# A change to a kernel

A Trainium2 kernel in raw Bass for eight cores. Each change is traced through the code before it is run; then its result is given, and at the end why.

## The inputs

From the reference program:

~~~python
kernel_name = 'mk_sandwich_d1_jaxref_1024_6fd208'
def setup_inputs(seed: int = 0):
    np.random.seed(seed)
    _w = jnp.asarray
    def _L0_attn_setup():
        import jax, jax.numpy as jnp
        import numpy as np
        _DENSE_LOCAL_W = 32
        _DYADIC = [48, 64, 96, 128, 192, 256, 384, 512, 768, 1024, 1536]
        OFFSETS = sorted(set(range(_DENSE_LOCAL_W + 1)) | set(_DYADIC))
        B, N, D, H = (2, 4096, 1024, 16)
        HD = D // H
        NEG = -1e+30
        def _shift(t, o):
            if o == 0:
                return t
            n = t.shape[2]
            return jnp.pad(t, ((0, 0), (0, 0), (o, 0), (0, 0)))[:, :, :n]
        key = jax.random.key(seed)
        ks = jax.random.split(key, 9)
        alphas = jnp.linspace(0.2, 2.0, H)
        delta = jnp.log1p(jnp.asarray(OFFSETS, dtype=jnp.float32))
        pos_bias = -delta[:, None] * alphas[None, :]
        return {'x': jax.random.normal(ks[0], (B, N, D), jnp.float32), 'qkv_w': jax.random.normal(ks[1], (3 * D, D), jnp.float32) * 0.02, 'qkv_b': jax.random.normal(ks[2], (3 * D,), jnp.float32) * 0.01, 'out_w': jax.random.normal(ks[3], (D, D), jnp.float32) * 0.02, 'out_b': jnp.zeros((D,), jnp.float32), 'gate_w': jax.random.normal(ks[4], (D, D), jnp.float32) * 0.02, 'gate_b': jnp.zeros((D,), jnp.float32), 'pos_bias': pos_bias, 'scale_embed': jax.random.normal(ks[5], (len(OFFSETS), HD), jnp.float32) * 0.02, 'if_gain': 1.0 + jax.random.normal(ks[6], (H,), jnp.float32) * 0.05}
    _L0_attn_in = _L0_attn_setup()
    def _L0_ffn_setup():
        import jax, jax.numpy as jnp
        import numpy as np
        OUT_FEATURES = 512
        IN_FEATURES = 512
        def _unfold_tt(G1, G2):
            W = jnp.einsum('abcd,cefg->abefdg', G1, G2)
            return W.reshape(OUT_FEATURES, IN_FEATURES)
        key = jax.random.key(seed)
        ks = jax.random.split(key, 5)
        std = np.sqrt(2.0 / IN_FEATURES).astype(np.float32)
        x = jax.random.normal(ks[0], (8, 4096, 2 * IN_FEATURES), dtype=jnp.float32)
        G1_R = jax.random.uniform(ks[1], (1, 32, 4, 32), jnp.float32, -std, std)
        G2_R = jax.random.uniform(ks[2], (4, 16, 1, 16), jnp.float32, -std, std)
        G1_I = jax.random.uniform(ks[3], (1, 32, 4, 32), jnp.float32, -std, std)
        G2_I = jax.random.uniform(ks[4], (4, 16, 1, 16), jnp.float32, -std, std)
        bias_real = jnp.zeros((OUT_FEATURES,), jnp.float32)
        bias_imag = jnp.zeros((OUT_FEATURES,), jnp.float32)
        return {'x': x, 'G1_R': G1_R, 'G2_R': G2_R, 'G1_I': G1_I, 'G2_I': G2_I, 'bias_real': bias_real, 'bias_imag': bias_imag}
    _L0_ffn_in = _L0_ffn_setup()
    _d = {
        "L0_attn_x": _L0_attn_in["x"],
        "L0_attn_qkv_w": _L0_attn_in["qkv_w"],
        "L0_attn_qkv_b": _L0_attn_in["qkv_b"],
        "L0_attn_out_w": _L0_attn_in["out_w"],
        "L0_attn_out_b": _L0_attn_in["out_b"],
        "L0_attn_gate_w": _L0_attn_in["gate_w"],
        "L0_attn_gate_b": _L0_attn_in["gate_b"],
        "L0_attn_pos_bias": _L0_attn_in["pos_bias"],
        "L0_attn_scale_embed": _L0_attn_in["scale_embed"],
        "L0_attn_if_gain": _L0_attn_in["if_gain"],
        "L0_ffn_G1_R": _L0_ffn_in["G1_R"],
        "L0_ffn_G2_R": _L0_ffn_in["G2_R"],
        "L0_ffn_G1_I": _L0_ffn_in["G1_I"],
        "L0_ffn_G2_I": _L0_ffn_in["G2_I"],
        "L0_ffn_bias_real": _L0_ffn_in["bias_real"],
        "L0_ffn_bias_imag": _L0_ffn_in["bias_imag"],
    }
    _x0 = _d["L0_attn_x"]
    _d["L0_attn_x"] = jax.random.normal(jax.random.fold_in(jax.random.key(seed), 1), (2, 8192, 1024), dtype=_x0.dtype)
    del _x0
    return _d
~~~

## The kernel

This version passes the check below.

~~~python
import contextlib
from collections import defaultdict
import numpy as np
import concourse.bass as bass
import concourse.mybir as mybir
from concourse.bass_utils import run_bass_kernel_spmd
F32 = mybir.dt.float32
F16 = mybir.dt.float16
AF = mybir.ActivationFunctionType
ALU = mybir.AluOpType
AX = mybir.AxisListType
B, N, D, H, HD = 2, 8192, 1024, 16, 64
TOK, HALO, TOT = 2048, 1536, 3584
NG = TOT // 512
NQ = TOK // 128
NU = 16
DENSE = list(range(33))
DYAD = [48, 64, 96, 128, 192, 256, 384, 512, 768, 1024, 1536]
OIDX = {o: i for i, o in enumerate(DENSE + DYAD)}
SLOT_OFF = [32 - s for s in range(33)] + [48] + \
           [256, 192, 128, 64] + [1536, 1024, 512] + [384, 96] + [768]
NS = len(SLOT_OFF)
CGROUPS = [(34, 4, 40, 2), (38, 3, 0, 16), (41, 2, 36, 9), (43, 1, 24, 1)]
LRUN, CRUN = 49, 47
WK = 112
ROW = H * WK
SKEW = ROW + 16
PIMG = 128 * 29696
NEG = -30000.0
CC = 48 + 128 + NS
ENGINES = ("sync", "tensor", "vector", "scalar", "gpsimd")
class Queues:
    def __init__(self):
        self.q = {e: [] for e in ENGINES}
        self.count = defaultdict(int)
    def op(self, eng, fn, *waits, done=True):
        tok = None
        if done:
            self.count[eng] += 1
            tok = (eng, self.count[eng])
        self.q[eng].append((fn, waits, tok, 1))
        return tok
    def dma(self, eng, slot, out, in_, *waits):
        self.count[slot] += 16
        tok = (slot, self.count[slot])
        self.q[eng].append((lambda e: e.dma_start(out=out, in_=in_), waits, tok, 16))
        return tok
    def emit(self, nc, stack):
        sems = {s: stack.enter_context(nc.semaphore("s_" + s)) for s in self.count}
        with nc.Block() as block:
            for eng in ENGINES:
                def body(e, ops=self.q[eng]):
                    seen = {}
                    for fn, waits, tok, amount in ops:
                        for w in waits:
                            if w is not None and seen.get(w[0], 0) < w[1]:
                                e.wait_ge(sems[w[0]], w[1])
                                seen[w[0]] = w[1]
                        if fn is None:
                            continue
                        ins = fn(e)
                        if tok is not None:
                            ins.then_inc(sems[tok[0]], amount)
                on_engine(block, eng)(body)
def on_engine(block, eng):
    return {"sync": block.sync, "tensor": block.tensor, "vector": block.vector,
            "scalar": block.scalar, "gpsimd": block.gpsimd}[eng]
def sv(h, off, *dims, p0=0, np_=128):
    pitch = h.shape[1]
    return bass.AP(h, p0 * pitch + off, [[pitch, np_]] + [list(d) for d in dims])
def build_program():
    nc = bass.Bass("TRN2", target_bir_lowering=False)
    t = {}
    def din(name, shape, dtype=F32):
        t[name] = nc.dram_tensor(name, shape, dtype, kind="ExternalInput")
    def dint(name, shape, dtype=F16):
        t[name] = nc.dram_tensor(name, shape, dtype, kind="Internal")
    din("xs", [TOT, D])
    for w in ("wk", "wq", "wg"):
        din(w, [4, 128, 2048])
    din("wv", [2, 128, 4096])
    din("wo", [128, 8192])
    din("consts", [128, CC])
    din("ob2", [2, D]); din("fb2", [2, D])
    din("pbm", [NU, 128, H * NS], F16)
    din("g1", [2, 4, 128, 128]); din("g2", [2, 128, 64])
    t["out"] = nc.dram_tensor("out", [TOK, D], F32, kind="ExternalOutput")
    dint("vimg", [TOT * D])
    dint("simg", [NQ * 128 * SKEW + 1024])
    dint("cimg", [NU * 128 * ROW + 1024])
    dint("plimg", [PIMG])
    dint("pcimg", [PIMG])
    dint("wbimg", [128 * 8192])
    es = contextlib.ExitStack()
    qs_ = Queues()
    op, dma = qs_.op, qs_.dma
    def sb(name, cols, dtype=F16):
        return es.enter_context(nc.sbuf_tensor(name, [128, cols], dtype))
    rk = sb("rk", 8 * TOT)
    rq = sb("rq", 8 * TOK)
    ry = sb("ry", 5 * 4096)
    rw0, rw1, rw2 = sb("rw0", 8192), sb("rw1", 8192), sb("rw2", 8192)
    rx = sb("rx", 3 * 1024, F32)
    rt = sb("rt", 2 * 1024)
    rv = sb("rv", 2 * 1024)
    rs = sb("rs", 2 * ROW)
    idb = sb("idb", 128)
    seb = sb("seb", NS)
    sel = sb("sel", 128)
    cst = sb("cst", CC, F32)
    zt = sb("zt", 1024)
    stt_ = sb("stt", 96, F32)
    smx = sb("smx", 48, F32)
    ps = es.enter_context(nc.psum_tensor("ps", [128, 4096], F32))
    ph = ps.bitcast(F16)
    kbc, qbc, gbc, vbc, hifg = (cst[:, 8 * i:8 * i + 8] for i in range(5))
    epsc = stt_[:, 95:96]
    bank = [None] * 8
    cl = dma("scalar", "cl", cst[:], t["consts"].ap())
    z0 = op("gpsimd", lambda e: e.memset(zt[:], 0.0))
    eps = op("vector", lambda e: e.memset(epsc, 1e-5))
    op("scalar", lambda e: e.activation(stt_[:, 94:95], epsc, AF.Sqrt), eps)
    def constants():
        op("vector", lambda e: e.tensor_copy(idb[:], cst[:, 48:176]), cl)
        op("vector", lambda e: e.tensor_scalar(seb[:], cst[:, 176:176 + NS], 8.0, None, ALU.mult))
        op("vector", lambda e: e.tensor_scalar(qbc, qbc, 0.125, None, ALU.mult))
        op("vector", lambda e: e.tensor_scalar(gbc, gbc, 0.5, None, ALU.mult))
        return op("vector", lambda e: e.tensor_scalar(hifg, hifg, 0.5, None, ALU.mult))
    xtok, xfree = {}, {}
    XB = [rx[:, i * 1024:(i + 1) * 1024] for i in range(3)] + [rv.bitcast(F32)[:, 0:1024]]
    XB += [rw1.bitcast(F32)[:, i * 1024:(i + 1) * 1024] for i in range(4)]
    def xr(tt):
        return XB[tt] if tt < 8 else XB[tt % 4]
    def x_load(tt):
        if tt < NG * 4:
            i = tt if tt < 8 else tt % 4
            xtok[tt] = dma("sync", f"xa{i}", xr(tt),
                           bass.AP(t["xs"], tt * 128 * D, [[D, 128], [1, D]]), xfree.get(tt))
    wkt, wqt, gts = {}, {}, []
    for i in range(8):
        x_load(i)
    def w_load(dst, name, n, *waits):
        c = 8192 // n
        return {i: dma("gpsimd", f"{name}{i}", dst[:, i * c:(i + 1) * c], t[name].ap()[i], *waits) for i in range(n)}
    def w_part(dst, name, i, *waits):
        return dma("gpsimd", f"{name}{i}", dst[:, i * 2048:(i + 1) * 2048], t[name].ap()[i], *waits)
    rqf = rq.bitcast(F32)
    GOFF = [oc * 1024 + 256 for oc in (5, 4)]
    wkt[0] = w_part(rw0, "wk", 0, xtok[0])
    wkt[1] = w_part(rw0, "wk", 1, xtok[2])
    wkt[2] = w_part(rw0, "wk", 2)
    wkt[3] = w_part(rw0, "wk", 3)
    def g_load(ri, *waits):
        gts.append((dma("gpsimd", f"ga{ri}", sv(rqf, GOFF[ri], [128, 4], [1, 128]),
                        bass.AP(t["g1"], ri * 4 * 128 * 128, [[128, 128], [128 * 128, 4], [1, 128]]), *waits),
                    dma("gpsimd", f"gb{ri}", sv(rqf, GOFF[ri] + 512, [1, 64]), t["g2"].ap()[ri])))
    for ri in range(2):
        g_load(ri)
    zeros = []
    for name in ("plimg", "pcimg"):
        o = 0
        while o < PIMG:
            n = min(128 * 4096, PIMG - o) // 128
            zeros.append((name, o, n))
            o += 128 * n
    zl = [None]
    def zero_fill(tok):
        if zeros:
            name, o, n = zeros.pop(0)
            src = sv(zt, 0, [0, n // 1024], [1, 1024])
            zl[0] = dma("scalar", "zero", bass.AP(t[name], o, [[n, 128], [1, n]]), src, z0, tok)
    AOFF, TOFF = 7 * 1024 + 256, 6 * 1024 + 256
    acc, tmp = sv(rqf, AOFF, [1, 512]), sv(rqf, TOFF, [1, 512])
    accw, tmpw = sv(rqf, AOFF, [16, 32], [1, 16]), sv(rqf, TOFF, [16, 32], [1, 16])
    W16 = [sv(rq, 2 * o + 1024, [1, 512]) for o in (AOFF, TOFF)]
    wst = {"tok": None, "free": [None, None], "n": 0}
    def w_step(k):
        ri, ic = k // 4, k % 4
        go, tk = GOFF[ri], wst["tok"]
        for c in range(4):
            a = sv(rqf, go + ic * 128 + c * 32, [1, 32], [0, 16])
            b = sv(rqf, go + 512 + c * 16, [0, 32], [1, 16])
            dst = accw if c == 0 else tmpw
            tk = op("gpsimd", lambda e, o_=dst, a_=a, b_=b: e.tensor_tensor(o_, a_, b_, ALU.mult), *gts[ri], tk)
            if c:
                tk = op("gpsimd", lambda e: e.tensor_tensor(acc, acc, tmp, ALU.add), tk)
        outs = [(1.0, [(ic, 0), (4 + ic, 1)])] if ri == 0 else \
               [(1.0, [(ic, 1)]), (-1.0, [(4 + ic, 0)])]
        last = tk
        for sign, places in outs:
            i = wst["n"] % 2
            wst["n"] += 1
            tk = op("gpsimd", lambda e, g=sign, w=W16[i]: e.tensor_scalar(w, acc, g, 0.0, ALU.mult, ALU.add),
                    last, wst["free"][i])
            for icg, oh in places:
                wst["free"][i] = dma("gpsimd", f"wb{i}", bass.AP(
                    t["wbimg"], icg * 1024 + oh * 512, [[8192, 128], [1, 512]]), W16[i], tk)
        wst["tok"] = tk
    y1t_tok, y1t_free = {}, [None, None]
    y1tok = {}
    trfree = [None]
    ysl = [(rw2, 0), (rw2, 4096)] + [(ry, i * 4096) for i in range(5)]
    def stats(src0, src1, base, *waits):
        st = [stt_[:, base:base + 6], stt_[:, base + 6:base + 12]]
        op("vector", lambda e: e.bn_stats(st[0], src0), *waits, done=False)
        b1 = op("vector", lambda e: e.bn_stats(st[1], src1))
        a = op("vector", lambda e: e.bn_aggr(stt_[:, base + 12:base + 14], stt_[:, base:base + 12]), b1)
        return a
    def ln_1(tt):
        x = xr(tt)
        base = (tt % 2) * 16
        a = stats(x[:, 0:512], x[:, 512:1024], base, xtok[tt])
        return op("scalar", lambda e: e.activation(stt_[:, base + 14:base + 15], stt_[:, base + 13:base + 14],
                                                   AF.Sqrt, bias=epsc), a, y1t_tok.get(tt - 2))
    def ln_2(tt, sq):
        x = xr(tt)
        y = rt[:, (tt % 2) * 1024:(tt % 2 + 1) * 1024]
        base = (tt % 2) * 16
        rstd, nmr, mean = (stt_[:, base + k:base + k + 1] for k in (14, 15, 12))
        r = op("vector", lambda e: e.reciprocal(rstd, rstd), sq)
        m = op("vector", lambda e: e.tensor_scalar(nmr, mean, rstd, -1.0, ALU.mult, ALU.mult), r)
        n = op("scalar", lambda e: e.activation(y, x, AF.Identity, bias=nmr, scale=rstd), m, y1t_free[tt % 2])
        y1t_tok[tt] = n
        nxt = tt + 8 if tt < 4 else tt + 4
        if nxt >= 8 and not 4 <= tt < 8:
            xfree[nxt] = n
            x_load(nxt)
    def ln_3(tt):
        g = tt // 4
        y = rt[:, (tt % 2) * 1024:(tt % 2 + 1) * 1024]
        for c in range(8):
            tp = op("tensor", lambda e, c=c: e.transpose(ph[:, 3 * 1024 + c * 128:3 * 1024 + (c + 1) * 128],
                                                         y[:, c * 128:(c + 1) * 128], idb[:]),
                    y1t_tok[tt], trfree[0], cc, done=(c == 7))
        y1t_free[tt % 2] = tp
        yt, yo = ysl[g]
        dst = sv(yt, yo + (tt % 4) * 128, [512, 8], [1, 128])
        src = sv(ph, 3 * 1024, [128, 8], [1, 128])
        trfree[0] = op("vector", lambda e: e.tensor_copy(dst, src), tp)
        y1tok[tt] = trfree[0]
    pjn, pjbanks = [0], [3]
    kev, qev = {}, {}
    vst = [None, None]
    vtok = {}
    def pj_bank():
        b = pjn[0] % pjbanks[0]
        pjn[0] += 1
        return b
    def fm_chunk(w, wt, g, oc, evict):
        b = pj_bank()
        yt, yo = ysl[g]
        for ic in range(8):
            wof = (oc // 2) * 2048 + ic * 256 + (oc % 2) * 128
            mm = op("tensor", lambda e, ic=ic, wof=wof: e.matmul(
                ps[:, b * 512:(b + 1) * 512], w[:, wof:wof + 128],
                yt[:, yo + ic * 512:yo + (ic + 1) * 512], start=(ic == 0), stop=(ic == 7)),
                wt[oc // 2], bank[b], *(y1tok[4 * g + j] for j in range(4)), done=(ic == 7))
        bank[b] = evict(ps[:, b * 512:(b + 1) * 512], mm)
        return mm
    def k_chunk(g, oc):
        def ev(src, mm):
            kev[g, oc] = op("scalar", lambda e: e.activation(
                rk[:, oc * TOT + g * 512:oc * TOT + (g + 1) * 512], src, AF.Identity, bias=kbc[:, oc:oc + 1]), mm, cc)
            return kev[g, oc]
        return fm_chunk(rw0, wkt, g, oc, ev)
    def q_chunk(g, oc):
        def ev(src, mm):
            qev[g, oc] = op("scalar", lambda e: e.activation(
                rq[:, oc * TOK + (g - 3) * 512:oc * TOK + (g - 2) * 512], src, AF.Identity,
                bias=qbc[:, oc:oc + 1], scale=0.125), mm, cc, *((wst["tok"], *wst["free"]) if g >= 4 else ()))
            return qev[g, oc]
        return fm_chunk(rw1, wqt, g, oc, ev)
    def v_chunk(tt, half, eng):
        g, s = tt // 4, tt % 2
        b = pj_bank()
        src = ps[:, b * 512:(b + 1) * 512]
        for ic in range(8):
            yt, yo = ysl[g]
            yo += ic * 512 + (tt % 4) * 128
            mm = op("tensor", lambda e, ic=ic, yo=yo: e.matmul(
                src, yt[:, yo:yo + 128], rw0[:, half * 4096 + ic * 512:half * 4096 + (ic + 1) * 512],
                start=(ic == 0), stop=(ic == 7)), wvt[half], bank[b], y1tok[tt], done=(ic == 7))
        dst = rv[:, s * 1024 + half * 512:s * 1024 + (half + 1) * 512]
        if eng == "scalar":
            bank[b] = op("scalar", lambda e: e.copy(dst, src), mm, vst[s])
        else:
            bank[b] = op("vector", lambda e: e.tensor_copy(dst, src), mm, vst[s])
        vtok[tt, half] = bank[b]
        if half == 1:
            vst[s] = dma("scalar", f"v{s}", bass.AP(t["vimg"], tt * 128 * D, [[D, 128], [1, D]]),
                         rv[:, s * 1024:(s + 1) * 1024], vtok[tt, 0], vtok[tt, 1])
            vdone[tt] = vst[s]
        return mm
    vdone, wvt = {}, {}
    qkn, rsn = [0], [0]
    rsfree = [None, None]
    sdone, cdone = {}, {}
    rstok = {}
    def qk_pair():
        b = 4 + 2 * (qkn[0] % 2)
        qkn[0] += 1
        return b
    def evict(eng, dst, src, *waits):
        if eng == "scalar":
            return op("scalar", lambda e: e.copy(dst, src), *waits)
        return op(eng, lambda e: e.tensor_copy(dst, src), *waits)
    def s_chunk(b, slot, c8, eng, mm):
        dst = sv(rs, slot * ROW + c8 * 8, [16, WK], [2, 4], [1, 2])
        src = sv(ps, b * 512, [1, WK], [WK, 4], [512, 2])
        bank[b] = bank[b + 1] = evict(eng, dst, src, mm, rsfree[slot])
        return bank[b]
    def local_chunk(qt, c8, eng):
        slot = (rsn[0] // 2) % 2
        rsn[0] += 1
        b = qk_pair()
        g = 3 + qt // 4
        n0 = qt * 128
        for hpl in range(4):
            hp = 4 * c8 + hpl
            for hb in range(2):
                for r in range(2):
                    mm = op("tensor", lambda e, hp=hp, hpl=hpl, hb=hb, r=r: e.matmul(
                        ps[hb * 64:(hb + 1) * 64, (b + r) * 512 + hpl * WK:(b + r) * 512 + (hpl + 1) * WK],
                        rq[r * 64:(r + 1) * 64, hp * TOK + n0 + hb * 64:hp * TOK + n0 + hb * 64 + 64],
                        rk[r * 64:(r + 1) * 64, hp * TOT + HALO + n0 + hb * 64 - 48:
                           hp * TOT + HALO + n0 + hb * 64 + 64],
                        start=True, stop=True, tile_position=(r * 64, hb * 64)),
                        bank[b], bank[b + 1], kev[g, hp], qev[g, hp], done=(hpl == 3 and hb == 1 and r == 1))
        rstok[c8] = s_chunk(b, slot, c8, eng, mm)
        if c8 == 1:
            for hb in range(2):
                rsfree[slot] = dma("sync", f"s{slot}",
                                   bass.AP(t["simg"], (qt * 128 + hb * 64) * SKEW, [[ROW, 64], [1, ROW]]),
                                   rs[hb * 64:(hb + 1) * 64, slot * ROW:(slot + 1) * ROW], rstok[0], rstok[1])
            sdone[qt] = rsfree[slot]
    sq = {}
    for i in range(6):
        if i < 5:
            sq[i] = ln_1(i)
        if i == 1:
            cc = constants()
        if 1 <= i < 5:
            ln_2(i - 1, sq[i - 1])
        if i >= 2:
            ln_3(i - 2)
    work = []
    for g in range(NG):
        work += [(k_chunk, g, oc) for oc in range(8)]
        if g >= 3:
            work += [(q_chunk, g, oc) for oc in range(8)]
    qk = []
    for n, (chunk, g, oc) in enumerate(work):
        tt = 4 + n // 2
        if n % 2 == 0:
            if n and tt - 1 < NG * 4:
                ln_3(tt - 1)
            if tt < NG * 4:
                ln_2(tt, sq[tt])
        elif tt + 1 < NG * 4:
            sq[tt + 1] = ln_1(tt + 1)
        mm = chunk(g, oc)
        if n % 4 == 3:
            k = n // 4
            if 1 <= k < 5:
                wqt[k - 1] = w_part(rw1, "wq", k - 1, mm, y1t_tok[3 + k])
            if k < 8:
                w_step(k)
            if k >= 6:
                zero_fill(mm)
        if chunk is k_chunk:
            lastk = mm
        elif oc == 7:
            qk += [(qt, c8) for qt in range((g - 3) * 4, (g - 2) * 4) for c8 in range(2)]
        if n % 2 == 1 and qk:
            local_chunk(*qk.pop(0), "vector")
    lastq = mm
    assert not zeros
    vst[0] = vst[1] = y1t_tok[NG * 4 - 1]
    wvt.update(w_load(rw0, "wv", 2, lastk))
    wgt = {}
    LB = [rw1[:, i * 784:(i + 1) * 784] for i in range(2)]
    CB = [rw1[:, 1568 + i * 752:1568 + (i + 1) * 752] for i in range(2)]
    PM = [rw1[:, 3072 + i * 704:3072 + (i + 1) * 704] for i in range(2)]
    PP = [rw1[:, 4480 + i * 704:4480 + (i + 1) * 704] for i in range(2)]
    QS = [rw1[:, 5888 + i * 704:5888 + (i + 1) * 704] for i in range(3)] + \
         [rt[:, i * 704:(i + 1) * 704] for i in range(2)] + [rx.bitcast(F16)[:, 4864:4864 + 704]]
    TB = [rx[:, i * 704:(i + 1) * 704] for i in range(2)]
    TH = [rx[:, 2048 + i * 512:2048 + (i + 1) * 512] for i in range(2)]
    NQS = len(QS)
    qsfree = [lastq] * NQS
    qstok = {}
    s1done, pdone, scat = {}, {}, {}
    gath = {}
    def coarse_qk(u, c8):
        slot = (rsn[0] // 2) % 2
        rsn[0] += 1
        b = qk_pair()
        for hpl in range(4):
            hp = 4 * c8 + hpl
            for k in range(2):
                for r in range(2):
                    mm = op("tensor", lambda e, hp=hp, hpl=hpl, k=k, r=r: e.matmul(
                        ps[k * 64:(k + 1) * 64, (b + r) * 512 + hpl * WK:(b + r) * 512 + (hpl + 1) * WK],
                        sv(rq, hp * TOK + 2 * u + k, [32, 64], p0=r * 64, np_=64),
                        sv(rk, hp * TOT + 2 * u + k, [32, WK], p0=r * 64, np_=64),
                        start=True, stop=True, tile_position=(r * 64, k * 64)),
                        bank[b], bank[b + 1], kev[6, 7], qev[6, 7], done=(hpl == 3 and k == 1 and r == 1))
        rstok[c8] = s_chunk(b, slot, c8, "scalar", mm)
        if c8 == 1:
            rsfree[slot] = dma("scalar", f"s{slot}", bass.AP(t["cimg"], u * 128 * ROW, [[ROW, 128], [1, ROW]]),
                               rs[:, slot * ROW:(slot + 1) * ROW], rstok[0], rstok[1])
            cdone[u] = rsfree[slot]
        return mm
    def coarse_qs(u):
        b = qk_pair()
        for hp in range(8):
            for k in range(2):
                for r in range(2):
                    mm = op("tensor", lambda e, hp=hp, k=k, r=r: e.matmul(
                        ps[k * 64:(k + 1) * 64, (b + r) * 512 + hp * NS:(b + r) * 512 + (hp + 1) * NS],
                        sv(rq, hp * TOK + 2 * u + k, [32, 64], p0=r * 64, np_=64),
                        seb[r * 64:(r + 1) * 64, :], start=True, stop=True, tile_position=(r * 64, k * 64)),
                        bank[b], bank[b + 1], cc, done=(hp == 7 and k == 1 and r == 1))
        s = u % NQS
        dst = sv(QS[s].tensor, QS[s].offset, [NS, 2], [2 * NS, 8], [1, NS])
        src = sv(ps, b * 512, [512, 2], [NS, 8], [1, NS])
        bank[b] = bank[b + 1] = qstok[u] = evict("scalar", dst, src, mm, qsfree[s])
        return mm
    def gather(v):
        s, eng, sm = v % 2, *(("gpsimd", v % 2) if v < NU - 1 else ("sync", 2))
        for k in range(2):
            gl = dma(eng, f"gl{sm}",
                     sv(rw1, s * 784, [1, 16 * LRUN], p0=k * 64, np_=64),
                     bass.AP(t["simg"], (2 * v + k) * SKEW, [[32 * SKEW, 64], [1, 16 * LRUN]]),
                     *(sdone[q] for q in range(NQ)), s1done.get(v - 2), lastq)
        for k in range(2):
            gc = dma(eng, f"gc{sm}",
                     sv(rw1, 1568 + s * 752, [1, 16 * CRUN], p0=k * 64, np_=64),
                     bass.AP(t["cimg"], (2 * v + k) * 64 * ROW, [[SKEW, 64], [1, 16 * CRUN]]),
                     cdone[v], s1done.get(v - 2))
        gp = dma(eng, f"gp{sm}", PM[s], t["pbm"].ap()[v], s1done.get(v - 2), lastq)
        gath[v] = (gl, gc, gp)
    mxd, Zd, rzd = (smx[:, 16 * i:16 * i + 16] for i in range(3))
    expt, dif = {}, {}
    def softmax_a(v):
        s = v % 2
        L, C, T, Q = LB[s], CB[s], TB[s], QS[v % NQS]
        T3 = T.rearrange("p (h s) -> p h s", h=16)
        gl, gc, gp = gath[v]
        def logits(slot0, n, src, first):
            o_ = sv(rx, T.offset + slot0, [NS, 16], [1, n])
            q_ = sv(Q.tensor, Q.offset + slot0, [NS, 16], [1, n])
            return op("vector", lambda e: e.scalar_tensor_tensor(o_, q_, 1.0, src, ALU.add, ALU.mult),
                      *first)
        w = (gl, gc, qstok[v], pdone.get(v - 2))
        logits(0, 33, sv(rw1, L.offset + 16 * 16, [1, 16], [16, 33]), w)
        logits(33, 1, sv(rw1, L.offset, [1, 16], [16, 1]), ())
        for s0, n, p0, st in CGROUPS:
            a = logits(s0, n, sv(rw1, C.offset + p0 * 16, [1, 16], [st * 16, n]), ())
        qsfree[v % NQS] = a
        s1done[v] = op("vector", lambda e: e.tensor_tensor(T, T, PM[s], ALU.add), a, gp)
        m = op("vector", lambda e: e.tensor_reduce(mxd, T3, AX.X, ALU.max), s1done[v])
        mb = sv(smx, 0, [1, 16], [0, NS])
        d = op("vector", lambda e: e.tensor_tensor(T3, T3, mb, ALU.subtract), m)
        dif[v] = d
    def softmax_e(v):
        T = TB[v % 2]
        expt[v] = op("scalar", lambda e: e.activation(T, T, AF.Exp), dif[v])
    def softmax_b(v):
        P_, T = PP[v % 2], TB[v % 2]
        T3 = T.rearrange("p (h s) -> p h s", h=16)
        z = op("vector", lambda e: e.tensor_reduce(Zd, T3, AX.X, ALU.add), expt[v])
        rz = op("vector", lambda e: e.reciprocal(rzd, Zd), z)
        po = P_.rearrange("p (s h) -> p s h", h=16)
        ti = sv(rx, T.offset, [1, NS], [NS, 16])
        rb = sv(smx, 32, [0, NS], [1, 16])
        pdone[v] = op("vector", lambda e: e.tensor_tensor(po, ti, rb, ALU.mult), rz, scat.get(v - 2))
    def scatter(v):
        P_ = PP[v % 2]
        sem = f"sc{v % 2}"
        for k in range(2):
            c = 2 * v + k
            dma("sync", sem, bass.AP(t["plimg"], c * SKEW + 256, [[32 * SKEW, 64], [1, 528]]),
                P_[k * 64:(k + 1) * 64, 0:528], pdone[v], zl[0])
            dma("sync", sem, bass.AP(t["plimg"], c * SKEW, [[32 * SKEW, 64], [1, 16]]),
                P_[k * 64:(k + 1) * 64, 528:544])
        for s0, n, p0, st in CGROUPS:
            scat[v] = dma("sync", sem,
                          bass.AP(t["pcimg"], v * 128 * SKEW + p0 * 16, [[SKEW, 128], [st * 16, n], [1, 16]]),
                          P_[:, s0 * 16:(s0 + n) * 16].rearrange("p (s h) -> p s h", h=16))
    CF = 0
    RB = [(rq, 11776), (rq, 8192), (rq, 9984), (rk, 16384), (rk, 16384 + ROW)]
    PHB = [(rk, 16384 + 2 * ROW), (rq, 13568)]
    VB = [(rk, 16384 + 3 * ROW + i * 2048) for i in range(3)] + [(rw1, i * 2048) for i in range(3)]
    PT = [rv, rs]
    prfree, vbfree, ptfree, phfree = [()] * 5, [()] * 6, [None] * 2, {}
    raw, vld, pcp, ptt = {}, {}, {}, {}
    def r_of(U):
        return U % 5 if U < NU else 3 + U % 2
    def ph_of(U):
        return U % 2 if U < NU else 0
    def v_of(U):
        return U % 6 if U < NU else (U - NU) % 3
    def raw_load(U, *waits):
        s, kind, idx = r_of(U), "cl"[U // NU], U % NU
        img = t["plimg"] if kind == "l" else t["pcimg"]
        rows, n = (64, ROW) if U < 5 else (32, 1280)
        for p0 in range(0, 128, rows):
            k0 = 512 if p0 % 64 else 0
            raw[U] = dma("sync", f"bp{s}", sv(RB[s][0], RB[s][1] + k0, [1, n], p0=p0, np_=rows),
                         bass.AP(img, (idx * 128 + p0 // 64 * 64) * SKEW + p0 % 64 * ROW + k0, [[ROW, rows], [1, n]]),
                         *prfree[s], *waits)
    def v_load(U):
        s, kind, idx = v_of(U), "cl"[U // NU], U % NU
        for half in range(2):
            if kind == "l":
                src = bass.AP(t["vimg"], (HALO + idx * 128 + half * 64 - 48) * D, [[D, WK], [1, D]])
            else:
                src = bass.AP(t["vimg"], (2 * idx + half) * D, [[32 * D, WK], [1, D]])
            vld[U] = dma("sync", f"bv{s}", sv(VB[s][0], VB[s][1] + half * 1024, [1, 1024], np_=WK), src, *vbfree[s],
                         *(vdone[tt] for tt in range(NG * 4)))
    def p_sort(U, hh, eng):
        (h, o), (hr, o_r), r = PHB[ph_of(U)], RB[r_of(U)], r_of(U)
        dst = sv(h, o + hh * 8 * WK, [WK, 8], [1, WK])
        src = sv(hr, o_r + hh * 8, [1, 8], [16, WK])
        pcp[U, hh] = evict(eng, dst, src, raw[U], phfree.get((ph_of(U), hh), lastqk))
        if hh == 1:
            prfree[r] = (pcp[U, 0], pcp[U, 1])
    def p_turn(U, hh, b, eng):
        hd, o = PHB[ph_of(U)]
        for h in range(8):
            tp = op("tensor", lambda e, h=h: e.transpose(
                bass.AP(ph, b * 1024 + h * 128, [[8192, WK], [1, 128]]),
                sv(hd, o + (hh * 8 + h) * WK, [1, WK]), idb[:]), pcp[U, hh], bank[b], done=(h == 7))
        phfree[ph_of(U), hh] = tp
        bank[b] = ptt[U, hh] = evict(eng, PT[U % 2][0:WK, hh * 1024:(hh + 1) * 1024],
                                     bass.AP(ph, b * 1024, [[8192, WK], [1, 1024]]), tp, ptfree[U % 2])
    def pv_unit(U, b):
        s = v_of(U)
        vh, vo = VB[s]
        if U >= NU:
            for q in range(2):
                op("tensor", lambda e, q=q: e.matmul(
                    sv(ps, (b + q) * 512, [128, 4], [1, 32], [32, 4]), idb[:],
                    sv(rk, CF + 4 * q * TOK + 4 * (U - NU), [TOK, 4], [64, 32], [1, 4]), start=True, stop=False),
                    cpart[NU - 1], bank[b], bank[b + 1], done=False)
        for half in range(2):
            for hp in range(8):
                for r in range(2):
                    h = 2 * hp + r
                    mm = op("tensor", lambda e, h=h, hp=hp, r=r, half=half: e.matmul(
                        ps[r * 64:(r + 1) * 64, b * 512 + hp * 128 + half * 64:b * 512 + hp * 128 + half * 64 + 64],
                        sv(vh, vo + half * 1024 + h * 64, [1, 64], np_=WK),
                        PT[U % 2][0:WK, h * 128 + half * 64:h * 128 + half * 64 + 64],
                        start=(U < NU), stop=(U < NU or (half == 1 and hp % 4 == 3)), tile_position=(0, r * 64)),
                        ptt[U, 0], ptt[U, 1], vld[U], bank[b], bank[b + 1], done=(hp == 7 and r == 1))
        vbfree[s], ptfree[U % 2] = (mm,), mm
        return mm
    def class_turn(U):
        b = qk_pair()
        p_turn(U, 0, b, "scalar")
        p_turn(U, 1, b + 1, "scalar")
    def class_sort(U):
        p_sort(U, 0, "vector")
        p_sort(U, 1, "vector")
    cpart = {}
    def class_pv(u):
        b = qk_pair()
        mm = pv_unit(u, b)
        src = sv(ps, b * 512, [128, 8], [1, 128])
        dst = sv(rk, CF + u * 128, [TOK, 8], [1, 128])
        bv = sv(cst, 24, [1, 8], [0, 128])
        cpart[u] = bank[b] = bank[b + 1] = op(
            "vector", lambda e: e.tensor_tensor(dst, src, bv, ALU.add), mm, lastqk)
    gslot = {3: 0, 4: 1, 5: 2, 6: 3}
    gtok, thfree, gn = {}, [None, None], [0]
    def g_chunk(g, oc):
        s = gn[0] % 2
        gn[0] += 1
        def ev(src, mm):
            th = op("scalar", lambda e: e.activation(TH[s], src, AF.Tanh, bias=gbc[:, oc:oc + 1], scale=0.5),
                    mm, thfree[s])
            dst = ry[:, gslot[g] * 4096 + oc * 512:gslot[g] * 4096 + (oc + 1) * 512]
            gtok[g, oc] = thfree[s] = op("gpsimd", lambda e: e.tensor_scalar(
                dst, TH[s], hifg[:, oc:oc + 1], hifg[:, oc:oc + 1], ALU.mult, ALU.add), th, gfree[g])
            return th
        return fm_chunk(rw2, wgt, g, oc, ev)
    XS = [rqf[:, 4096 + i * 1024:4096 + (i + 1) * 1024] for i in range(4)]
    obr, fbr = rt[:, 0:1024], rt[:, 1024:2048]
    brt = []
    bias = [(k, i) for i in range(2) for k in (range(-1, 3) if i == 0 else range(3))]
    def bias_step():
        if not bias:
            return
        k, i = bias.pop(0)
        hi = rs[0:2, 2048:3072]
        bs = (rx[0:2, 0:1024], rw1.bitcast(F32)[0:2, 3072:4096])
        dst = (obr, fbr)[i]
        a = brt[-1] if brt else None
        if k < 0:
            for j, nm in enumerate(("ob2", "fb2")):
                bld[j] = dma("gpsimd", f"br{j}", bs[j], t[nm].ap(), pdone[NU - 1])
            bld[2] = op("gpsimd", lambda e: e.memset(rt[:], 0.0), rsfree[0], rsfree[1], qsfree[3], qsfree[4])
            a = op("gpsimd", lambda e: e.memset(sel[:], 0.0), bld[2])
            a = op("gpsimd", lambda e: e.memset(sel[0:2, :], 1.0), a)
        elif k == 0:
            a = op("gpsimd", lambda e: e.tensor_copy(hi, bs[i]), bld[i], a)
        elif k == 1:
            a = op("vector", lambda e: e.tensor_tensor(dst[0:2, :], bs[i], hi, ALU.subtract), a, bld[2])
        else:
            a = op("gpsimd", lambda e: e.tensor_copy(dst[0:1, :], hi[0:1, :]), a)
        brt.append(a)
    bld = {}
    gfree = {}
    lastqk = None
    wbl = wol = None
    gwork = [(g, oc) for g in range(3, NG) for oc in range(8)]
    def g_next(n):
        for _ in range(n):
            if gwork:
                g, oc = gwork.pop(0)
                mm = g_chunk(g, oc)
                if oc == 7:
                    gfree[g + 1] = mm
    wbig, wo_ = rw0, rq
    vwork = [(tt, half) for tt in range(NG * 4) for half in range(2)]
    bank_v, y01free = [None], []
    def v_next(n):
        for _ in range(n):
            if vwork:
                tt, half = vwork.pop(0)
                mm = v_chunk(tt, half, "scalar")
                if (tt, half) == (7, 1):
                    y01free.append(mm)
                if (tt, half) == (11, 1):
                    gfree[3] = mm
                bank_v[0] = mm
    while qk:
        local_chunk(*qk.pop(0), "vector")
        v_next(1)
    NB = 33
    for s in range(NB):
        if s < 16:
            coarse_qk(s, 0)
            v_next(1)
            coarse_qk(s, 1)
            v_next(1)
        if s < 16:
            if s >= 2:
                softmax_a(s - 2)
                softmax_e(s - 2)
            lastqk = coarse_qs(s)
            if s >= 2:
                v_next(1)
            if s in (4, 6, 8, 10):
                wgt[s // 2 - 2] = w_part(rw2, "wg", s // 2 - 2, *y01free)
        elif s == 16:
            v_next(len(vwork))
            gather(15)
            prfree = [(lastqk,)] * 5
            vbfree[0:3] = [(lastqk,)] * 3
            thfree[0] = thfree[1] = qsfree[5]
            ptfree[0], ptfree[1] = vst[0], rsfree[0]
            op("scalar", None, vst[0], vst[1], rsfree[0], rsfree[1], done=False)
            op("vector", None, vst[0], vst[1], rsfree[0], rsfree[1], done=False)
            for u in range(5):
                raw_load(u, scat[u])
            softmax_b(13)
            scatter(13)
            for u in range(3):
                v_load(u)
            g_next(3)
            softmax_a(14)
            g_next(2)
            softmax_e(14)
            class_sort(0)
            class_turn(0)
            softmax_b(14)
            scatter(14)
            class_sort(1)
            g_next(3)
            softmax_a(15)
        else:
            w = s - 17
            U = {12: 16, 13: 17, 15: 18}.get(w, w + 5 if w < 11 else None)
            if U is not None:
                raw_load(U, *((scat[U],) if U < NU else (scat[v] for v in range(NU))))
            g_next(2 - w % 2)
            class_turn(w + 1)
            class_sort(w + 2)
            class_pv(w)
            if w == 0:
                softmax_e(15)
                softmax_b(15)
                scatter(15)
                vbfree[3:6] = [(scat[NU - 2], scat[NU - 1], pdone[NU - 1])] * 3
                for u in range(3, 6):
                    v_load(u)
            U = {12: 16, 13: 17, 14: 18}.get(w, w + 6 if w < 10 else None)
            if U is not None:
                v_load(U)
            if w >= 2:
                bias_step()
            if 1 <= w < 9:
                i = w - 1
                wol = dma("gpsimd", "wol", wo_[:, i * 1024:(i + 1) * 1024],
                          bass.AP(t["wo"], i * 1024, [[8192, 128], [1, 1024]]), lastqk)
            if 12 < w < 15:
                i = w - 13
                wbl = dma("gpsimd", "wbl", wbig[:, i * 4096:(i + 1) * 4096],
                          bass.AP(t["wbimg"], i * 4096, [[8192, 128], [1, 4096]]),
                          bank_v[0], wst["free"][0], wst["free"][1])
        if 0 < s < 16:
            gather(s - 1)
        if s < 16 and s - 3 in range(NU):
            softmax_b(s - 3)
            scatter(s - 3)
    while bias:
        bias_step()
    smlast = pdone[NU - 1]
    FO = [rx[:, i * 1024:(i + 1) * 1024] for i in range(2)]
    GA = [rw1[:, (2 + i) * 1024:(3 + i) * 1024] for i in range(2)]
    X2 = [rw1[:, (4 + i) * 1024:(5 + i) * 1024] for i in range(2)]
    XT = [rw1[:, (6 + i) * 1024:(7 + i) * 1024] for i in range(2)]
    xsl, xsfree = {}, [pcp[12, 1]] + [pcp[15, 1]] + [phfree[1, 1]] * 2
    odone = []
    pvm, gat, opm, x1t, c1t, x2t, x2f, ffm, aggt, xtt = ({} for _ in range(10))
    def sc(i, n=1):
        return stt_[:, i:i + n]
    def x_again(tt):
        if tt < NQ:
            xsl[tt] = dma("sync", f"xs{tt % 4}", XS[tt % 4],
                          bass.AP(t["xs"], (HALO + tt * 128) * D, [[D, 128], [1, D]]), xsfree[tt % 4])
    opb, ffb = {}, {}
    pjn[0], pjbanks[0] = 0, 4
    def d_pv(tt):
        pvm[tt] = pv_unit(NU + tt, 5)
    def d_gate(tt):
        g = 3 + tt // 4
        src = sv(ps, 5 * 512, [128, 8], [1, 128])
        gsrc = sv(ry, gslot[g] * 4096 + (tt % 4) * 128, [512, 8], [1, 128])
        go = GA[tt % 2].rearrange("p (a n) -> p a n", a=8)
        bank[5] = bank[6] = gat[tt] = op("vector", lambda e: e.tensor_tensor(go, src, gsrc, ALU.mult),
                                         pvm[tt], gtok[g, 7], opm.get(tt - 2), smlast)
    def proj(src, w, wrow, half, *waits):
        b = pj_bank()
        dst = ps[:, b * 512:(b + 1) * 512]
        op("tensor", lambda e: e.matmul(dst, sel[:], wrow[:, half * 512:(half + 1) * 512], start=True, stop=False),
           bank[b], brt[-1], *waits, done=False)
        for ic in range(8):
            mm = op("tensor", lambda e, ic=ic: e.matmul(
                dst, src[:, ic * 128:(ic + 1) * 128], w[:, ic * 1024 + half * 512:ic * 1024 + (half + 1) * 512],
                start=False, stop=(ic == 7)), done=(ic == 7))
        return b, mm
    def d_op(tt, half):
        opb[tt, half], opm[tt] = proj(GA[tt % 2], wo_, obr, half, gat[tt], wol)
    def d_ln(tt):
        X = XS[tt % 4]
        src = [ps[:, opb[tt, h] * 512:(opb[tt, h] + 1) * 512] for h in range(2)]
        Xh = [X[:, h * 512:(h + 1) * 512] for h in range(2)]
        a = stats(src[0], src[1], 0, opm[tt])
        q = op("scalar", lambda e: e.activation(sc(14), sc(13), AF.Sqrt, bias=epsc), a)
        r = op("vector", lambda e: e.reciprocal(sc(14), sc(14)), q)
        c1 = sc(80 + tt % 4)
        for h in range(2):
            x1t[tt] = bank[opb[tt, h]] = op("vector", lambda e, h=h: e.scalar_tensor_tensor(
                Xh[h], src[h], sc(14), Xh[h], ALU.mult, ALU.add), r, xsl[tt])
        op("vector", lambda e: e.tensor_tensor(c1, sc(12), sc(14), ALU.mult), done=False)
        a = stats(Xh[0], Xh[1], 16, x1t[tt])
        q = op("scalar", lambda e: e.activation(sc(30), sc(29), AF.Sqrt, bias=epsc), a)
        r = op("vector", lambda e: e.reciprocal(sc(30), sc(30)), q)
        m = op("vector", lambda e: e.tensor_scalar(sc(31), sc(28), sc(30), -1.0, ALU.mult, ALU.mult), r)
        x2t[tt] = op("scalar", lambda e: e.activation(X2[tt % 2], X, AF.Identity, bias=sc(31), scale=sc(30)),
                     m, x2f.get(tt - 2))
    def d_tr(tt):
        for c in range(8):
            tp = op("tensor", lambda e, c=c: e.transpose(ph[:, 7 * 1024 + c * 128:7 * 1024 + (c + 1) * 128],
                                                         X2[tt % 2][:, c * 128:(c + 1) * 128], idb[:]),
                    x2t[tt], bank[7], done=(c == 7))
        x2f[tt] = tp
        bank[7] = xtt[tt] = op("scalar", lambda e: e.copy(XT[tt % 2], ph[:, 7168:8192]), tp, brt[-1], ffm.get(tt - 2))
    def d_ffn(tt):
        for half in range(2):
            ffb[tt, half], ffm[tt] = proj(XT[tt % 2], wbig, fbr, half, xtt[tt], wbl)
    def ff_src(tt):
        return [ps[:, ffb[tt, h] * 512:(ffb[tt, h] + 1) * 512] for h in range(2)]
    def d_fin1(tt):
        src = ff_src(tt)
        a = stats(src[0], src[1], 32, ffm[tt])
        aggt[tt] = op("scalar", lambda e: e.activation(sc(46), sc(45), AF.Sqrt, bias=epsc), a)
    def d_fin2(tt):
        r = op("vector", lambda e: e.reciprocal(sc(46), sc(46)), aggt[tt])
        m = op("vector", lambda e: e.scalar_tensor_tensor(
            sc(47), sc(44), sc(46), sc(80 + tt % 4), ALU.mult, ALU.add), r)
        m = op("vector", lambda e: e.tensor_scalar(sc(47), sc(47), -1.0, None, ALU.mult), m)
        fom[tt] = m
    def d_fo(tt):
        src, m = ff_src(tt), fom[tt]
        for h in range(2):
            fo = FO[tt % 2][:, h * 512:(h + 1) * 512]
            fot[tt] = bank[ffb[tt, h]] = op(
                "scalar", lambda e, fo=fo, h=h: e.activation(fo, src[h], AF.Identity, bias=sc(47), scale=sc(46)),
                m, fofree[tt % 2])
    fofree, fot, fom = [brt[-1]] * 2, {}, {}
    def d_out(tt):
        X = XS[tt % 4]
        a = op("gpsimd" if tt < NQ - 2 else "vector",
               lambda e: e.tensor_tensor(X, X, FO[tt % 2], ALU.add), fot[tt], x2t[tt])
        fofree[tt % 2] = a
        xsfree[tt % 4] = dma("sync", f"o{tt % 4}", bass.AP(t["out"], tt * 128 * D, [[D, 128], [1, D]]), X, a)
        odone.append(xsfree[tt % 4])
    bank[3] = trfree[0]
    for tt in range(4):
        x_again(tt)
    for s in range(NQ + 4):
        old, tr, pj = (s - 3 if 0 <= s - 3 < NQ else None, s - 2 if 0 <= s - 2 < NQ else None,
                       s - 1 if 0 <= s - 1 < NQ else None)
        if s + 3 < NQ:
            raw_load(NU + s + 3)
        if s + 1 < NQ:
            p_turn(NU + s + 1, 0, 4, "scalar")
        if s + 2 < NQ:
            p_sort(NU + s + 2, 0, "gpsimd")
        if old is not None:
            d_fin1(old)
        if s < NQ:
            d_pv(s)
            if s + 3 < NQ:
                v_load(NU + s + 3)
        if old is not None:
            d_fin2(old)
        if s < NQ:
            d_gate(s)
        if pj is not None:
            d_op(pj, 0)
        if tr is not None:
            d_tr(tr)
        if s + 1 < NQ:
            p_turn(NU + s + 1, 1, 4, "scalar")
        if s + 2 < NQ:
            p_sort(NU + s + 2, 1, "gpsimd")
        if old is not None:
            d_fo(old)
        if pj is not None:
            d_op(pj, 1)
        if pj is not None:
            d_ln(pj)
        g_next(3)
        if tr is not None:
            d_ffn(tr)
        if old is not None:
            d_out(old)
        if s >= 3:
            x_again(s + 1)
    op("sync", None, *odone[-4:], done=False)
    with nc.allow_non_contiguous_dma(reason="skewed rows"):
        qs_.emit(nc, es)
    es.close()
    return nc
def _g1(g1):
    g1 = np.asarray(g1, np.float32).reshape(32, 4, 32)
    p = np.arange(128)
    out = np.empty((4, 128, 4, 32), np.float32)
    for c in range(4):
        for ic in range(4):
            out[ic, :, c, :] = g1[:, c, ic * 8 + p // 16].T
    return out.reshape(4, 128, 128)
def _g2(g2):
    g2 = np.asarray(g2, np.float32).reshape(4, 16, 16)
    p = np.arange(128)
    out = np.empty((128, 4, 16), np.float32)
    for c in range(4):
        out[:, c, :] = g2[c, :, p % 16]
    return out.reshape(128, 64)
def _wchunks(wT, n):
    w = wT.reshape(8, 128, n, 1024 // n)
    return np.ascontiguousarray(w.transpose(2, 1, 0, 3).reshape(n, 128, 8192 // n))
def _cols(v):
    return np.ascontiguousarray(np.asarray(v, np.float32).reshape(8, 128).T)
def _build_inputs(ins):
    x = np.asarray(ins["L0_attn_x"], np.float32)
    qkv = np.asarray(ins["L0_attn_qkv_w"], np.float32)
    qkvb = np.asarray(ins["L0_attn_qkv_b"], np.float32)
    se = np.asarray(ins["L0_attn_scale_embed"], np.float32)
    pb = np.asarray(ins["L0_attn_pos_bias"], np.float32)
    sidx = [OIDX[o] for o in SLOT_OFF]
    seT = np.ascontiguousarray(se[sidx].T)
    fb = np.concatenate([np.asarray(ins["L0_ffn_bias_real"], np.float32),
                         np.asarray(ins["L0_ffn_bias_imag"], np.float32)])
    ob = np.asarray(ins["L0_attn_out_b"], np.float32)
    woT = np.asarray(ins["L0_attn_out_w"], np.float32).T
    consts = np.zeros((128, CC), np.float32)
    for i, v in enumerate((qkvb[1024:2048], qkvb[0:1024], ins["L0_attn_gate_b"], qkvb[2048:3072],
                           np.repeat(np.asarray(ins["L0_attn_if_gain"], np.float32), HD))):
        consts[:, 8 * i:8 * i + 8] = _cols(v)
    consts[0, 41] = 1.0
    consts[:, 48:176] = np.eye(128, dtype=np.float32)
    consts[:, 176:] = np.concatenate([seT, seT], axis=0)
    common = dict(
        wq=_wchunks(qkv[0:1024].T, 4), wk=_wchunks(qkv[1024:2048].T, 4),
        wv=_wchunks(qkv[2048:3072].T, 2), wg=_wchunks(np.asarray(ins["L0_attn_gate_w"], np.float32).T, 4),
        wo=np.ascontiguousarray(woT.reshape(8, 128, 1024).transpose(1, 0, 2).reshape(128, 8192)),
        ob2=np.stack([ob, ob]), fb2=np.stack([fb, fb]), consts=consts,
        g1=np.stack([_g1(ins["L0_ffn_G1_R"]), _g1(ins["L0_ffn_G1_I"])]),
        g2=np.stack([_g2(ins["L0_ffn_G2_R"]), _g2(ins["L0_ffn_G2_I"])]),
    )
    tok = (32 * np.arange(64)[None, None, :] + 2 * np.arange(NU)[:, None, None]
           + np.arange(2)[None, :, None]).reshape(NU, 128)
    in_maps = []
    for core in range(8):
        b, qq = core // 4, core % 4
        s0 = qq * TOK
        xs = np.zeros((TOT, D), np.float32)
        src = x[b, max(s0 - HALO, 0): s0 + TOK]
        xs[TOT - src.shape[0]:] = src
        pbm = np.empty((NU, 128, H, NS), np.float32)
        for s, o in enumerate(SLOT_OFF):
            ok = (s0 + tok) >= o
            pbm[:, :, :, s] = np.where(ok[:, :, None], pb[OIDX[o]][None, None, :], NEG)
        in_maps.append(dict(common, xs=xs, pbm=pbm.reshape(NU, 128, H * NS).astype(np.float16)))
    return in_maps
_prog_cache = {}
def kernel(**inputs):
    in_maps = _build_inputs(inputs)
    if "nc" not in _prog_cache:
        _prog_cache["nc"] = build_program()
    nc = _prog_cache["nc"]
    res = run_bass_kernel_spmd(nc, in_maps, core_ids=list(range(8)))
    out = np.empty((B, N, D), np.float32)
    for core in range(8):
        b, qq = core // 4, core % 4
        out[b, qq * TOK:(qq + 1) * TOK] = res.results[core]["out"]
    return out
~~~

## The check

Each version is built for the chip and then run in the instruction-level simulator with its race detector on. The run must end, and the outputs must be finite and agree with the reference within bounds. A version can fail by a data race, a semaphore race, a deadlock, NaN or inf, wrong values, a read of memory that it has not written, or a refusal by the build. The simulator fills memory that was never written with NaN and refuses most reads of bytes that still belong to an earlier tile. The race detector takes semaphore waits and drains, with what follows from them, as order. Queue order serves between TensorE's matmuls and transposes, except in the row-tile case below; on another engine it does not order a compute instruction's write after an earlier compute instruction's read, whatever the distance. It also counts as data races, when nothing orders them, two engines on one PSUM bank and 32-partition quadrant, reads included; two matmuls from different row tiles of one tiling mode into one bank and quadrant; and two Pool instructions in which different Q7 cores both read or both write the same 16 partitions, the cores being counted from each operand's start partition. A wait on an engine's compute instruction covers its earlier compute instructions. Most reads of SBUF or PSUM bytes last written under another tensor's name are refused, padding included.

## Change 1, to the kernel above

~~~diff
--- before.py
+++ after.py
@@ -200,10 +200,10 @@
     y1tok = {}
     trfree = [None]
     ysl = [(rw2, 0), (rw2, 4096)] + [(ry, i * 4096) for i in range(5)]
-    def stats(src0, src1, base, *waits):
+    def stats(src0, src1, base, *waits, second=None):
         st = [stt_[:, base:base + 6], stt_[:, base + 6:base + 12]]
         op("vector", lambda e: e.bn_stats(st[0], src0), *waits, done=False)
-        b1 = op("vector", lambda e: e.bn_stats(st[1], src1))
+        b1 = op("vector", lambda e: e.bn_stats(st[1], src1), second)
         a = op("vector", lambda e: e.bn_aggr(stt_[:, base + 12:base + 14], stt_[:, base:base + 12]), b1)
         return a
     def ln_1(tt):
@@ -731,7 +731,7 @@
         if tt < NQ:
             xsl[tt] = dma("sync", f"xs{tt % 4}", XS[tt % 4],
                           bass.AP(t["xs"], (HALO + tt * 128) * D, [[D, 128], [1, D]]), xsfree[tt % 4])
-    opb, ffb = {}, {}
+    opb, ffb, oph, trq = {}, {}, {}, {}
     pjn[0], pjbanks[0] = 0, 4
     def d_pv(tt):
         pvm[tt] = pv_unit(NU + tt, 5)
@@ -742,7 +742,7 @@
         go = GA[tt % 2].rearrange("p (a n) -> p a n", a=8)
         bank[5] = bank[6] = gat[tt] = op("vector", lambda e: e.tensor_tensor(go, src, gsrc, ALU.mult),
                                          pvm[tt], gtok[g, 7], opm.get(tt - 2), smlast)
-    def proj(src, w, wrow, half, *waits):
+    def proj(src, w, wrow, half, *waits, late=None):
         b = pj_bank()
         dst = ps[:, b * 512:(b + 1) * 512]
         op("tensor", lambda e: e.matmul(dst, sel[:], wrow[:, half * 512:(half + 1) * 512], start=True, stop=False),
@@ -750,15 +750,16 @@
         for ic in range(8):
             mm = op("tensor", lambda e, ic=ic: e.matmul(
                 dst, src[:, ic * 128:(ic + 1) * 128], w[:, ic * 1024 + half * 512:ic * 1024 + (half + 1) * 512],
-                start=False, stop=(ic == 7)), done=(ic == 7))
+                start=False, stop=(ic == 7)), late if ic == 4 else None, done=(ic == 7))
         return b, mm
     def d_op(tt, half):
         opb[tt, half], opm[tt] = proj(GA[tt % 2], wo_, obr, half, gat[tt], wol)
+        oph[tt, half] = opm[tt]
     def d_ln(tt):
         X = XS[tt % 4]
         src = [ps[:, opb[tt, h] * 512:(opb[tt, h] + 1) * 512] for h in range(2)]
         Xh = [X[:, h * 512:(h + 1) * 512] for h in range(2)]
-        a = stats(src[0], src[1], 0, opm[tt])
+        a = stats(src[0], src[1], 0, oph[tt, 0], second=oph[tt, 1])
         q = op("scalar", lambda e: e.activation(sc(14), sc(13), AF.Sqrt, bias=epsc), a)
         r = op("vector", lambda e: e.reciprocal(sc(14), sc(14)), q)
         c1 = sc(80 + tt % 4)
@@ -773,15 +774,21 @@
         x2t[tt] = op("scalar", lambda e: e.activation(X2[tt % 2], X, AF.Identity, bias=sc(31), scale=sc(30)),
                      m, x2f.get(tt - 2))
     def d_tr(tt):
-        for c in range(8):
-            tp = op("tensor", lambda e, c=c: e.transpose(ph[:, 7 * 1024 + c * 128:7 * 1024 + (c + 1) * 128],
-                                                         X2[tt % 2][:, c * 128:(c + 1) * 128], idb[:]),
-                    x2t[tt], bank[7], done=(c == 7))
+        for q in range(2):
+            for c in range(4 * q, 4 * q + 4):
+                tp = op("tensor", lambda e, c=c: e.transpose(ph[:, 7 * 1024 + c * 128:7 * 1024 + (c + 1) * 128],
+                                                             X2[tt % 2][:, c * 128:(c + 1) * 128], idb[:]),
+                        x2t[tt], bank[7], done=(c % 4 == 3))
+            trq[tt, q] = tp
         x2f[tt] = tp
-        bank[7] = xtt[tt] = op("scalar", lambda e: e.copy(XT[tt % 2], ph[:, 7168:8192]), tp, brt[-1], ffm.get(tt - 2))
+        for q in range(2):
+            xtt[tt, q] = op("scalar", lambda e, q=q: e.copy(
+                XT[tt % 2][:, q * 512:(q + 1) * 512], ph[:, 7168 + q * 512:7168 + (q + 1) * 512]),
+                trq[tt, q], brt[-1], ffm.get(tt - 2))
+        bank[7] = xtt[tt, 1]
     def d_ffn(tt):
         for half in range(2):
-            ffb[tt, half], ffm[tt] = proj(XT[tt % 2], wbig, fbr, half, xtt[tt], wbl)
+            ffb[tt, half], ffm[tt] = proj(XT[tt % 2], wbig, fbr, half, xtt[tt, 0], wbl, late=xtt[tt, 1])
     def ff_src(tt):
         return [ps[:, ffb[tt, h] * 512:(ffb[tt, h] + 1) * 512] for h in range(2)]
     def d_fin1(tt):
@@ -831,18 +838,17 @@
             d_fin2(old)
         if s < NQ:
             d_gate(s)
+        if old is not None:
+            d_fo(old)
         if pj is not None:
             d_op(pj, 0)
+            d_op(pj, 1)
         if tr is not None:
             d_tr(tr)
         if s + 1 < NQ:
             p_turn(NU + s + 1, 1, 4, "scalar")
         if s + 2 < NQ:
             p_sort(NU + s + 2, 1, "gpsimd")
-        if old is not None:
-            d_fo(old)
-        if pj is not None:
-            d_op(pj, 1)
         if pj is not None:
             d_ln(pj)
         g_next(3)
~~~

### Trace

1. The hunks in order.
   - `stats`: gains `second`, a wait on the second `bn_stats`.
   - Dictionaries: `oph`, `trq` are added.
   - `proj`: gains `late`, a wait placed on the matmul with `ic == 4`.
   - `d_op`: records `oph[tt, half]`. `d_ln` waits for half 0 on the first `bn_stats` and for half 1 on the second (projection banks 0 to 3).
   - `d_tr`: the eight transposes into bank 7 signal twice, at c=3 and c=7. One scalar copy `ph[:, 7168:8192]` becomes two copies of 512 fp16 columns, each on its own signal.
   - `d_ffn`: starts on `xtt[tt, 0]` and passes `xtt[tt, 1]` as `late`.
   - Main loop: `d_fo(old)` moves ahead of `d_op(pj, 0)`, and `d_op(pj, 1)` follows half 0 directly.

2. `stats`. Can the defaulted wait break other callers? `ln_1` and `d_fin1` leave `second=None`, and `emit` skips it through `if w is not None`. Their two sources are covered by the first instruction's waits on the same queue. `bn_aggr` waits on `b1`, and a wait on an engine's compute instruction covers its earlier compute instructions, so the unsignalled first `bn_stats` is included.

3. `d_ln`. Does the early first `bn_stats` read a bank that TensorE is writing?
   - `g_next` needs `gwork`: it holds 32 entries. Stage 16 takes 3+2+3 = 8, and w = 0..15 takes 8·2 + 8·1 = 24. It is empty in the last loop, so only `proj` draws banks there.
   - s=1: op(0) takes banks 0 and 1. s=2: op(1) takes 2 and 3, ffn(0) takes 0 and 1. s=3: op(2) takes 2 and 3, ffn(1) takes 0 and 1. The pattern then repeats to the end.
   - While VectorE reads half 0 in bank 2, TensorE writes half 1 in bank 3. These are separate banks.
   - The later `scalar_tensor_tensor` reads of both banks come after `second` on the vector queue and after `r`. Both are therefore ordered after `oph[tt, 1]`.

4. Moved `d_fo`. Are its inputs issued before it? `fom[old]` comes from `d_fin2(old)`, placed earlier, and `fofree` from earlier trips. The banks that it frees (0 and 1, from ffn) are next taken by `d_ffn(tr)`, which is emitted later and reads `bank[b]` then. `d_op` uses 2 and 3, freed by the previous `d_ln`; at s=2, its banks 2 and 3 carry the tokens of the last gate evictions or the `bank[3] = trfree[0]` line. No wait points at a later instruction, so no cycle appears. `sc(46)` and `sc(47)` are rewritten next trip: `sc(46)` by the scalar Sqrt, later on the queue that ran `d_fo`, and `sc(47)` by VectorE after `r`, which waits `aggt`, a scalar token later than `d_fo`. The `sc(46)` rewrite also has the vector chain between: `d_fin1` waits `ffm`, whose `proj` waited `bank[b]`, the `d_fo` token. At s=4, for instance, ffn(2) took bank 0 only after `d_fo` of tile 0 or 1. That order holds.

5. `d_ffn` and `late`. Do the matmuls with ic 0..3 read only the first copy's columns? They read `src[:, 0:512]` of `XT[tt % 2]`, which copy q=0 writes. At ic=4 the queue waits `xtt[tt, 1]`, and ic 5..7 follow in that queue. The second half's `proj` carries the same waits. Overwriting `XT` two tiles later is closed by `ffm.get(tt - 2)` on both copies.

6. `d_tr`, tt = 0. `ph` is the fp16 view of `ps`, 8192 columns in 8 banks, so 1024 columns a bank.
   - Transposes c=0..3 write columns 7168..7679, and c=4..7 write 7680..8191. Both ranges lie in bank 7, on all 128 partitions, hence all four quadrants.
   - Waits of transposes c=4..7: `x2t[tt], bank[7]`. `bank[7]` is still the previous user's token, because it is reassigned only after both copies are emitted.
   - Copy q=0 waits `trq[tt, 0], brt[-1], ffm.get(tt - 2)`. `trq[tt, 0]` is the token of c=3 alone.

7. Is copy q=0 ordered after c=7 by anything else? The scalar queue's earlier waits on the `tensor` semaphore are for values below `trq[tt, 0]`. `brt[-1]` belongs to bias preparation. None reaches c=4. In the other direction, c=4..7 wait for no scalar instruction of this tile. So after c=3 signals, TensorE writes columns 7680..8191 of bank 7 while ScalarE reads columns 7168..7679 of bank 7, with nothing between them.

8. Does the disjointness of the columns save it? The Trainium skill's PSUM page says that a TensorE write and a ScalarE read in one bank and 32-partition quadrant collide even at disjoint columns, and that guarding must go by bank and quadrant. The check counts this as a data race also. In the earlier version the single copy waited on c=7, so all eight writes preceded the read.

9. A middle trip, tt = 7: the tokens are larger, the waits have the same shape, and `bank[7]` is `xtt[6, 1]`. It orders c=0 after the previous tile's copies and does nothing inside the tile. At tt = 15 it is the same. The overlap therefore recurs sixteen times.

10. Copy q=1 waits `trq[tt, 1]`, after all the writes, and runs after copy q=0 on one engine. The next tile's transposes wait `xtt[tt, 1]`, which covers copy q=0. Only the pair in steps 6 and 7 stays open.

11. Other failure kinds: operands are ordinary fp16 copies and transposes of the former kind, no buffer is new, and values would be right in a run without a collision. The `tensor`, `vector`, `scalar` and `gpsimd` semaphores are still incremented by one engine each.

12. Weighing: one unordered pair was found, the transposes c=4..7 against copy q=0 on bank 7. It does not depend on the schedule, since no wait exists in either direction. The forecast is a data race reported in the first `d_tr`, as a PSUM bank conflict.

Verdict before the run: it fails with a data race (chance of passing: 3 in 100).

### Result

The version failed with a data race.

~~~text
PsumBankConflict: PSUM bank conflict (core 0): Activation READ(ps) and the earlier PE WRITE(ps) both use PSUM bank 7, partitions 0-31, and nothing orders them: the earlier instruction is PE instruction #4138 and engine Activation is only synchronized with PE instructions through #4134.
Prior Instruction I-5147 :  PE Matmult out=[dt.float16@ps_set+8064:[[8192, 128], [1, 128]]] in=[dt.float16@idb_set:[[128, 128], [1, 128]], dt.float16@rw1_set+4992:[[8192, 128], [1, 128]]] start_tensor_calc=True stop_tensor_calc=True is_transpose=True tile_size=(128, 128) tile_position=(0, 0)  update:S[s_tensor]++1
Current Instruction I-8982 : ACT TensorCopy out=[dt.float16@rw1_set+6144:[[8192, 128], [1, 512]]] in=[dt.float16@ps_set+7168:[[8192, 128], [1, 512]]]  update:S[s_scalar]++1
  F
~~~

## Why change 1 failed

Another version passed the same check. Against the failing version:

~~~diff
--- before.py
+++ after.py
@@ -731,7 +731,7 @@
         if tt < NQ:
             xsl[tt] = dma("sync", f"xs{tt % 4}", XS[tt % 4],
                           bass.AP(t["xs"], (HALO + tt * 128) * D, [[D, 128], [1, D]]), xsfree[tt % 4])
-    opb, ffb, oph, trq = {}, {}, {}, {}
+    opb, ffb, oph = {}, {}, {}
     pjn[0], pjbanks[0] = 0, 4
     def d_pv(tt):
         pvm[tt] = pv_unit(NU + tt, 5)
@@ -778,13 +778,12 @@
             for c in range(4 * q, 4 * q + 4):
                 tp = op("tensor", lambda e, c=c: e.transpose(ph[:, 7 * 1024 + c * 128:7 * 1024 + (c + 1) * 128],
                                                              X2[tt % 2][:, c * 128:(c + 1) * 128], idb[:]),
-                        x2t[tt], bank[7], done=(c % 4 == 3))
-            trq[tt, q] = tp
+                        x2t[tt], bank[7], done=(c == 7))
         x2f[tt] = tp
         for q in range(2):
             xtt[tt, q] = op("scalar", lambda e, q=q: e.copy(
                 XT[tt % 2][:, q * 512:(q + 1) * 512], ph[:, 7168 + q * 512:7168 + (q + 1) * 512]),
-                trq[tt, q], brt[-1], ffm.get(tt - 2))
+                tp, brt[-1], ffm.get(tt - 2))
         bank[7] = xtt[tt, 1]
     def d_ffn(tt):
         for half in range(2):
~~~

`d_tr` put a completion on c=3 as well as c=7 (`done=(c % 4 == 3)`), and the first scalar copy waits `trq[tt, 0]`, the c=3 token. Transposes c=4..7 are not ordered against that copy. They write fp16 columns 7680..8191 of `ph`; the copy reads 7168..7679. The columns are disjoint but all lie in bank 7, on all quadrants.

The message names the pair: the PE write at `ps_set+8064` is 7168 + 7·128, so c=7. The ACT read starts at 7168 for 512 columns. PE #4138 minus #4134 is 4, which fits c=7 against c=3. The source `rw1_set+4992` is 4096 + 896, so `X2[0]`.

The deciding rule is that order is needed by bank and 32-partition quadrant. The message states it, and so does the Trainium skill's PSUM page.

In the passing kernel the single copy waited on c=7. The repair's `tp`, the c=7 token, on both copies restores that order, which is the cure; `done=(c == 7)` and deleting `trq` are cleanup.

A chip would be harmed when the accesses overlap: the skill page reports `PSUM_COLLISION` and mostly wrong data for a ScalarE read beside a TensorE write, disjoint columns included. Not run on a chip.

The trace in hindsight. The forecast was right, and for the real cause: steps 6 to 8 decided it.

Step 3 is false in "The pattern then repeats to the end": 31 bank pairs precede `d_ffn(15)` at s=17, so it starts at index 62 and takes banks 2 and 3.

Step 4 is false for tile 15 in two places. "0 and 1, from ffn" should be 2 and 3. "whose `proj` waited `bank[b]`, the `d_fo` token" should be `x1t[15]`, from `d_ln(15)`. There the `sc(46)` rewrite is ordered instead by `d_out(14)`, on VectorE since 14 is not below `NQ - 2`, waiting `fot[14]` before `d_fin1(15)`, and by the `xtt[15, 1]` wait in `d_ffn(15)`, a scalar token later than `d_fo(14)`. "next taken by `d_ffn(tr)`" also fails for tiles 14 and 15, whose banks nothing takes again.

Step 7 is too wide in "c=4..7 wait for no scalar instruction of this tile": they wait `x2t[tt]`, a scalar activation of the same tile. It is issued before copy q=0, so it does not order c=4..7 against that copy, and the conclusion stands.

The repaired version passes with the `late` and `second` waits and the moved `d_fo` intact, which settles those doubts for the simulator only.

To carry over. When one PSUM evacuation is split into copies with earlier signals, check whether the matmuls or transposes still outstanding write the same bank and 32-partition quadrant; disjoint columns do not make the early copy safe.
